# A change to a kernel

A Trainium2 kernel in Tile for eight cores. Each change is traced through the code before it is run; then its result is given, and at the end why.

## The inputs

From the reference program:

~~~python
kernel_name = 'mk_xattn_ffn_d1_seqx_r8_a23d23'
~~~

The reference program's inputs, by name, type and shape, before any split over the cores:

~~~text
x: bfloat16 [32, 64, 128]
ctx_1024: bfloat16 [32, 64, 128]
fside_BxSx3_0: bfloat16 [32, 64, 3]
L0_xattn_Wq: bfloat16 [128, 128]
L0_xattn_bq: bfloat16 [128]
L0_xattn_Wk: bfloat16 [128, 128]
L0_xattn_bk: bfloat16 [128]
L0_xattn_Wv: bfloat16 [128, 128]
L0_xattn_bv: bfloat16 [128]
L0_xattn_Wo: bfloat16 [128, 128]
L0_xattn_bo: bfloat16 [128]
L0_xattn_dist_emb: bfloat16 [33, 16]
L0_ffn_gate_wi: bfloat16 [128, 512]
L0_ffn_gate_bi: bfloat16 [512]
L0_ffn_gate_wo: bfloat16 [512, 128]
L0_ffn_gate_bo: bfloat16 [128]
L0_ffn_exp_wi: bfloat16 [8, 128, 512]
L0_ffn_exp_bi: bfloat16 [8, 512]
L0_ffn_exp_wo: bfloat16 [8, 512, 128]
L0_ffn_exp_bo: bfloat16 [8, 128]
~~~

## The kernel

This version passes the check below.

~~~python
import math
import ml_dtypes
import numpy as np
from concourse import bass, mybir
BF = mybir.dt.bfloat16
F32 = mybir.dt.float32
ACTF = mybir.ActivationFunctionType
ALU = mybir.AluOpType
AX = mybir.AxisListType
SELU_L = 1.0507009873554805
SELU_A = 1.6732632423543772
NB = 4
L = 64
D = 128
H = 16
HD = 8
E = 8
F = 512
FC = 4
NTOK = NB * L
def input_shard_spec():
    ax = ("core_a", "core_b", "hbm")
    return {
        "x": (ax, None, None),
        "ctx_1024": (ax, None, None),
        "fside_BxSx3_0": (ax, None, None),
    }
def _consts():
    p = np.arange(128)
    ident = np.eye(128)
    mask_h = (p[:, None] // HD == np.arange(H)[None, :]) / math.sqrt(HD)
    mask_ks = (p[:, None] // 32 == np.arange(4)[None, :])
    small = np.concatenate([ident, mask_h * 0 + (mask_h > 0), mask_ks], axis=1)
    k = np.arange(64)
    b = np.arange(32) - 16.0
    dl = np.eye(64)
    top = (dl[:, :, None] * (2 * b)[None, None, :]).reshape(64, 2048)
    bot = (-dl[:, :, None] * np.ones(32)[None, None, :]).reshape(64, 2048)
    sel = np.concatenate([top, bot], axis=0)
    bb = (p % 32) - 16.0
    colf = np.stack([bb * bb - 0.5, -100.0 * bb * bb], axis=1)
    return (small.astype(ml_dtypes.bfloat16), sel.astype(ml_dtypes.bfloat16), colf.astype(np.float32))
def bc(ap, axis, n):
    v = ap.unsqueeze(axis)
    shape = list(v.shape)
    shape[axis] = n
    return v.to_broadcast(shape)
def kernel(tc, ins, outs):
    nc = tc.nc
    out = outs[0]
    x, ctx, fs = ins["x"], ins["ctx_1024"], ins["fside_BxSx3_0"]
    small_np, sel_np, colf_np = _consts()
    small_d = nc.inline_tensor(small_np, name="c_small")
    sel_d = nc.inline_tensor(sel_np, name="c_sel")
    colf_d = nc.inline_tensor(colf_np, name="c_colf")
    with (
        tc.sbuf_pool(name="c", bufs=1) as cp,
        tc.sbuf_pool(name="w", bufs=3) as wp,
        tc.psum_pool(name="ps", bufs=2) as pp,
    ):
        fs2 = fs[:, :, :].rearrange("b k c -> b (k c)").flatten()
        pq = cp.tile([128, NB, L, 3], BF, name="pq")
        nc.sync.dma_start(out=pq[:].rearrange("p b k c -> p (b k c)"), in_=bc(fs2, 0, 128))
        pk = cp.tile([128, NB, 3], BF, name="pk")
        fsk = fs[:, :, :].rearrange("b k c -> k b c")
        nc.scalar.dma_start(out=pk[0:64], in_=fsk)
        nc.scalar.dma_start(out=pk[64:128], in_=fsk)
        xt = cp.tile([128, 2, D], BF, name="xt")
        nc.sync.dma_start(out=xt[:], in_=x[:, :, :].rearrange("(t b) s d -> (b s) t d", b=2))
        ct = cp.tile([128, 2, D], BF, name="ct")
        nc.sync.dma_start(out=ct[:], in_=ctx[:, :, :].rearrange("(t b) s d -> (b s) t d", b=2))
        small = cp.tile([128, 148], BF, name="small")
        nc.scalar.dma_start(out=small[:], in_=small_d[:, :])
        ident = small[:, 0:128]
        mask_h = small[:, 128:144]
        mask_ks = small[:, 144:148]
        wqkvo = []
        for nm in ("Wq", "Wk", "Wv", "Wo"):
            t = cp.tile([D, D], BF, name=nm)
            nc.scalar.dma_start(out=t[:], in_=ins["L0_xattn_" + nm][:, :])
            wqkvo.append(t)
        Wq, Wk, Wv, Wo = wqkvo
        bqk = cp.tile([D, 2], BF, name="bqk")
        nc.gpsimd.dma_start(out=bqk[:, 0:1], in_=ins["L0_xattn_bq"][:].unsqueeze(1))
        nc.gpsimd.dma_start(out=bqk[:, 1:2], in_=ins["L0_xattn_bk"][:].unsqueeze(1))
        brow = cp.tile([1, 2, D], BF, name="brow")
        nc.gpsimd.dma_start(out=brow[:, 0, :], in_=ins["L0_xattn_bv"][:].unsqueeze(0))
        nc.gpsimd.dma_start(out=brow[:, 1, :], in_=ins["L0_xattn_bo"][:].unsqueeze(0))
        colf = cp.tile([128, 2], F32, name="colf")
        nc.sync.dma_start(out=colf[:], in_=colf_d[:, :])
        sel = cp.tile([128, 64, 32], BF, name="sel")
        nc.sync.dma_start(out=sel[:].rearrange("p a b -> p (a b)"), in_=sel_d[:, :])
        emb = cp.tile([128, 2, H], BF, name="emb")
        de = ins["L0_xattn_dist_emb"]
        nc.sync.dma_start(out=emb[:, 1, :], in_=bc(de[32, :], 0, 128))
        for g in range(4):
            nc.sync.dma_start(out=emb[32 * g:32 * g + 32, 0, :], in_=de[0:32, :])
        gwi = cp.tile([D, F], BF, name="gwi")
        nc.scalar.dma_start(out=gwi[:], in_=ins["L0_ffn_gate_wi"][:, :])
        gwo = cp.tile([D, FC, D], BF, name="gwo")
        nc.scalar.dma_start(out=gwo[:], in_=ins["L0_ffn_gate_wo"][:, :].rearrange("(p c) h -> p c h", c=FC))
        birow = cp.tile([1, 9, F], BF, name="birow")
        nc.sync.dma_start(out=birow[:, 0:1, :], in_=ins["L0_ffn_gate_bi"][:].unsqueeze(0).unsqueeze(0))
        nc.sync.dma_start(out=birow[:, 1:9, :], in_=ins["L0_ffn_exp_bi"][:, :].unsqueeze(0))
        borow = cp.tile([1, 9, D], BF, name="borow")
        nc.sync.dma_start(out=borow[:, 0:1, :], in_=ins["L0_ffn_gate_bo"][:].unsqueeze(0).unsqueeze(0))
        nc.sync.dma_start(out=borow[:, 1:9, :], in_=ins["L0_ffn_exp_bo"][:, :].unsqueeze(0))
        ewi = cp.tile([D, E, F], BF, name="ewi")
        ewo = cp.tile([D, E, FC, D], BF, name="ewo")
        for g in range(4):
            e2 = slice(2 * g, 2 * g + 2)
            nc.sync.dma_start(out=ewi[:, e2, :], in_=ins["L0_ffn_exp_wi"][e2, :, :].rearrange("e h f -> h e f"))
            nc.scalar.dma_start(out=ewo[:, e2], in_=ins["L0_ffn_exp_wo"][e2, :, :].rearrange("e (p c) h -> p e c h", c=FC))
        ones = cp.tile([1, 256], BF, name="ones")
        nc.vector.memset(ones[:], 1.0)
        mhalf = cp.tile([128, 2], F32, name="mhalf")
        nc.vector.memset(mhalf[:], -0.5)
        half = cp.tile([128, 256], F32, name="half")
        nc.vector.memset(half[:], 0.5)
        vm = cp.tile([128, NB, 8, D], BF, name="vm")
        nc.gpsimd.memset(vm[:].rearrange("p a b c -> p (a b c)"), 0.0)
        om = cp.tile([128, 8, D], BF, name="om")
        nc.gpsimd.memset(om[:].rearrange("p b c -> p (b c)"), 0.0)
        for c in range(2):
            v = om[64 * c:64 * c + 64].rearrange("p b c -> p (b c)")
            for hp in range(8):
                o = hp * D + 16 * hp + 8 * c
                nc.gpsimd.memset(v[:, o:o + 8], 1.0)
        lna = cp.tile([128, 1], F32, name="lna")
        nc.vector.memset(lna[:], math.log(SELU_A))
        dif = cp.tile([128, NB, L, 3], F32, name="dif")
        nc.vector.tensor_tensor(out=dif[:], in0=pq[:], in1=bc(pk[:], 2, L), op=ALU.subtract)
        sq = cp.tile([128, NB * L, 3], F32, name="sq")
        nc.scalar.activation(out=sq[:].rearrange("p a c -> p (a c)"), in_=dif[:].rearrange("p b k c -> p (b k c)"), func=ACTF.Square)
        s2 = cp.tile([128, 256], F32, name="s2")
        nc.vector.tensor_tensor(out=s2[:], in0=sq[:, :, 0], in1=sq[:, :, 1], op=ALU.add)
        nc.vector.tensor_tensor(out=s2[:], in0=s2[:], in1=sq[:, :, 2], op=ALU.add)
        t = cp.tile([128, 256], F32, name="t")
        nc.gpsimd.tensor_tensor(out=t[:], in0=s2[:], in1=half[:], op=ALU.pow)
        u = cp.tile([128, 256], F32, name="u")
        nc.vector.tensor_scalar(out=u[:], in0=t[:], scalar1=6.4, scalar2=32.0, op0=ALU.mult, op1=ALU.min)
        u2 = cp.tile([128, 256], F32, name="u2")
        nc.vector.tensor_scalar(out=u2[:], in0=u[:], scalar1=-0.5 + 2.0 ** -16, scalar2=8388608.0, op0=ALU.add, op1=ALU.add)
        nn = cp.tile([128, 256], BF, name="nn")
        nc.vector.tensor_scalar(out=nn[:], in0=u2[:], scalar1=-8388608.0, scalar2=-16.0, op0=ALU.add, op1=ALU.add)
        nc.vector.tensor_tensor(out=nn[64:128], in0=nn[64:128], in1=nn[64:128], op=ALU.mult)
        embd = cp.tile([128, H], BF, name="embd")
        nc.vector.tensor_tensor(out=embd[:], in0=emb[:, 0, :], in1=emb[:, 1, :], op=ALU.subtract)
        embbd = cp.tile([128, 4, H], BF, name="embbd")
        nc.vector.tensor_tensor(out=embbd[:], in0=bc(embd[:], 1, 4), in1=bc(mask_ks, 2, H), op=ALU.mult)
        def layernorm(src, dst, tag):
            st = wp.tile([128, 2, 6], F32, name="st" + tag)
            mv = wp.tile([128, 2, 2], F32, name="mv" + tag)
            for i in range(2):
                nc.vector.bn_stats(out=st[:, i, :], in_=src[:, i, :])
                nc.vector.bn_aggr(out=mv[:, i, :], in_=st[:, i, :])
            ve = wp.tile([128, 2], F32, name="ve" + tag)
            nc.vector.tensor_scalar(out=ve[:], in0=mv[:, :, 1], scalar1=1e-5, scalar2=None, op0=ALU.add)
            rs = wp.tile([128, 2], F32, name="rs" + tag)
            nc.gpsimd.tensor_tensor(out=rs[:], in0=ve[:], in1=mhalf[:], op=ALU.pow)
            for i in range(2):
                nc.vector.tensor_scalar(out=dst[:, i, :], in0=src[:, i, :], scalar1=mv[:, i, 0:1], scalar2=rs[:, i:i + 1], op0=ALU.subtract, op1=ALU.mult)
        def transpose2(src, dst):
            ps = pp.tile([128, 2, 128], BF, name="tp", tag="s")
            for i in range(2):
                nc.tensor.transpose(ps[:, i, :], src[:, i, :], ident)
            nc.scalar.copy(out=dst[:], in_=ps[:].rearrange("p a b -> p (a b)"))
        xn = cp.tile([128, 2, D], BF, name="xn")
        layernorm(xt, xn, "1")
        xnT = cp.tile([128, NTOK], BF, name="xnT")
        ctT = cp.tile([128, NTOK], BF, name="ctT")
        transpose2(ct, ctT)
        transpose2(xn, xnT)
        bqf = cp.tile([D, 2], F32, name="bqf")
        nc.vector.tensor_copy(out=bqf[:], in_=bqk[:])
        psk = pp.tile([128, NTOK], F32, name="psk", tag="s")
        nc.tensor.matmul(psk[:], lhsT=Wk[:], rhs=ctT[:], start=True, stop=True)
        kT = cp.tile([128, NB, L], BF, name="kT")
        nc.scalar.activation(out=kT[:].rearrange("p b k -> p (b k)"), in_=psk[:], func=ACTF.Identity, bias=bqf[:, 1:2])
        kTm = cp.tile([128, NB, L, H], BF, name="kTm")
        for b in range(NB):
            eng = nc.gpsimd if b % 2 else nc.vector
            eng.tensor_tensor(out=kTm[:, b], in0=bc(kT[:, b, :], 2, H), in1=bc(mask_h, 1, L), op=ALU.mult)
        psq = pp.tile([128, NTOK], F32, name="psq", tag="s")
        nc.tensor.matmul(psq[:], lhsT=Wq[:], rhs=xnT[:], start=True, stop=True)
        qT = cp.tile([128, NTOK], BF, name="qT")
        nc.vector.tensor_scalar(out=qT[:], in0=psq[:], scalar1=bqf[:, 0:1], scalar2=1.0 / math.sqrt(HD), op0=ALU.add, op1=ALU.mult)
        for b in range(NB):
            psv = pp.tile([128, D], F32, name="psv", tag="s")
            ctb = wp.tile([128, 2, L], BF, name="ctb")
            nc.vector.tensor_copy(out=ctb[:], in_=bc(ctT[:, L * b:L * b + L], 1, 2))
            nc.tensor.matmul(psv[:], lhsT=ctb[:].rearrange("p a b -> p (a b)"), rhs=Wv[:], start=True, stop=False)
            nc.tensor.matmul(psv[:], lhsT=ones[:, 0:128], rhs=brow[:, 0, :], start=False, stop=True)
            for c in range(2):
                dst = vm[64 * c:64 * c + 64, b].rearrange("p a b -> p (a b)")
                dst = bass.AP(tensor=dst.tensor, offset=dst.offset + 8 * c, ap=[list(dst.ap[0]), [D + 16, 8], [1, 8]])
                srcv = psv[64 * c:64 * c + 64, :].rearrange("p (hp two d) -> p hp two d", two=2, d=8)[:, :, c, :]
                nc.vector.tensor_copy(out=dst, in_=srcv)
        S = []
        for pr in range(2):
            s = pp.tile([128, L, H], F32, name="S", tag="big")
            S.append(s)
            for kh in range(2):
                for hb in range(2):
                    b = 2 * pr + hb
                    nc.tensor.matmul(
                        s[64 * hb:64 * hb + 64, 32 * kh:32 * kh + 32, :].rearrange("p k h -> p (k h)"),
                        lhsT=qT[:, L * b:L * b + L],
                        rhs=kTm[:, b, 32 * kh:32 * kh + 32, :].rearrange("p k h -> p (k h)"),
                        start=True, stop=False, skip_group_check=True)
        for j2 in range(8):
            ps = pp.tile([128, 2, 256], F32, name="selp", tag="sel")
            oh = wp.tile([128, 2, 256], BF, name="oh")
            for jj in range(2):
                j = 2 * j2 + jj
                nc.tensor.matmul(ps[:, jj, :], lhsT=sel[:, 4 * j:4 * j + 4, :].rearrange("p a b -> p (a b)"), rhs=nn[:], start=True, stop=True)
            if j2 % 2 == 0:
                nc.scalar.activation(out=oh[:], in_=ps[:], func=ACTF.Exp, scale=100.0, bias=colf[:, 1:2])
            else:
                nc.vector.tensor_scalar(out=oh[:], in0=ps[:], scalar1=colf[:, 0:1], scalar2=None, op0=ALU.is_ge)
            for jj in range(2):
                j = 2 * j2 + jj
                for pr in range(2):
                    nc.tensor.matmul(
                        S[pr][:, 4 * j:4 * j + 4, :].rearrange("p k h -> p (k h)"),
                        lhsT=oh[:, jj, 128 * pr:128 * pr + 128],
                        rhs=embbd[:].rearrange("p a h -> p (a h)"),
                        start=False, stop=False, skip_group_check=True)
        oT = cp.tile([128, NTOK], BF, name="oT")
        for pr in range(2):
            s = S[pr]
            nm = wp.tile([128, H], BF, name="nm")
            nc.vector.tensor_reduce(out=nm[:], in_=s[:].rearrange("p k h -> p h k"), axis=AX.X, op=ALU.max, negate=True)
            for kh in range(2):
                nc.tensor.matmul(
                    s[:, 32 * kh:32 * kh + 32, :].rearrange("p k h -> p (k h)"),
                    lhsT=ident, rhs=bc(nm[:], 1, 32), start=False, stop=True, skip_group_check=True)
            P = wp.tile([128, H, L], BF, name="P")
            nc.scalar.activation(out=P[:], in_=s[:].rearrange("p k h -> p h k"), func=ACTF.Exp)
            pt = pp.tile([128, 8, 128], BF, name="pt", tag="sel")
            for hp in range(8):
                nc.tensor.transpose(pt[:, hp, :], P[:, 2 * hp:2 * hp + 2, :].rearrange("p a b -> p (a b)"), ident)
            pT = wp.tile([128, 8, 128], BF, name="pT")
            nc.vector.tensor_copy(out=pT[:, 0:4], in_=pt[:, 0:4])
            nc.scalar.copy(out=pT[:, 4:8], in_=pt[:, 4:8])
            po = pp.tile([128, 2, 128], F32, name="po", tag="s")
            for hp in range(8):
                nc.tensor.matmul(po[:, 1, :], lhsT=om[:, hp, :], rhs=pT[:, hp, :], start=(hp == 0), stop=(hp == 7))
            for hb in range(2):
                for hp in range(8):
                    nc.tensor.matmul(po[:, 0, 64 * hb:64 * hb + 64], lhsT=vm[:, 2 * pr + hb, hp, :], rhs=pT[:, hp, 64 * hb:64 * hb + 64], start=(hp == 0), stop=(hp == 7))
            rc = wp.tile([128, 128], F32, name="rc")
            nc.vector.reciprocal(out=rc[:], in_=po[:, 1, :])
            nc.vector.tensor_tensor(out=oT[:, 128 * pr:128 * pr + 128], in0=po[:, 0, :], in1=rc[:], op=ALU.mult)
        x1 = cp.tile([128, 2, D], F32, name="x1")
        pw = pp.tile([128, 2, D], F32, name="pw", tag="s")
        for i in range(2):
            nc.tensor.matmul(pw[:, i, :], lhsT=oT[:, 128 * i:128 * i + 128], rhs=Wo[:], start=True, stop=False)
            nc.tensor.matmul(pw[:, i, :], lhsT=ones[:, 0:128], rhs=brow[:, 1, :], start=False, stop=True)
        nc.vector.tensor_tensor(out=x1[:], in0=pw[:], in1=xt[:], op=ALU.add)
        yn = cp.tile([128, 2, D], BF, name="yn")
        layernorm(x1, yn, "2")
        ynT = cp.tile([128, NTOK], BF, name="ynT")
        transpose2(yn, ynT)
        bos = cp.tile([1, 9, D], BF, name="bos")
        nc.gpsimd.tensor_scalar(out=bos[:].rearrange("p a b -> p (a b)"), in0=borow[:].rearrange("p a b -> p (a b)"), scalar1=1.0 / SELU_L, scalar2=None, op0=ALU.mult)
        def ffn(e, wi, wo):
            ph = pp.tile([128, FC, NTOK], F32, name="ph", tag="big")
            bi = birow[:, e, :].rearrange("p (f c) -> p f c", c=FC)
            wv = wi.rearrange("p (f c) -> p f c", c=FC)
            for c in range(FC):
                nc.tensor.matmul(ph[:, c, :], lhsT=wv[:, :, c], rhs=ynT[:], start=True, stop=False)
                nc.tensor.matmul(ph[:, c, :], lhsT=bi[:, :, c], rhs=ones[:], start=False, stop=True)
            ex = wp.tile([128, FC, NTOK], BF, name="ex")
            nc.scalar.activation(out=ex[:], in_=ph[:], func=ACTF.Exp, bias=lna[:])
            em = wp.tile([128, FC, NTOK], BF, name="em")
            nc.gpsimd.tensor_scalar(out=em[:], in0=ex[:], scalar1=SELU_A, scalar2=-SELU_A, op0=ALU.min, op1=ALU.add)
            hh = wp.tile([128, FC, NTOK], BF, name="hh")
            nc.vector.scalar_tensor_tensor(out=hh[:], in0=ph[:], scalar=0.0, in1=em[:], op0=ALU.max, op1=ALU.add)
            po = pp.tile([128, 2, D], F32, name="pfo", tag="s")
            for i in range(2):
                for c in range(FC):
                    nc.tensor.matmul(po[:, i, :], lhsT=hh[:, c, 128 * i:128 * i + 128], rhs=wo[:, c, :], start=(c == 0), stop=False)
                nc.tensor.matmul(po[:, i, :], lhsT=ones[:, 0:128], rhs=bos[:, e, :], start=False, stop=True)
            return po
        pg = ffn(0, gwi[:], gwo[:])
        m8 = cp.tile([128, 2, 8], F32, name="m8")
        for i in range(2):
            nc.vector.max(out=m8[:, i, :], in_=pg[:, i, :])
        den = cp.tile([128, 2], F32, name="den")
        nc.vector.tensor_tensor(out=den[:], in0=m8[:, :, 0], in1=m8[:, :, 1], op=ALU.add)
        rden = cp.tile([128, 2], F32, name="rden")
        nc.vector.reciprocal(out=rden[:], in_=den[:])
        we = cp.tile([128, 2, 8], F32, name="we")
        for i in range(2):
            nc.vector.tensor_scalar(out=we[:, i, :], in0=pg[:, i, 0:8], scalar1=m8[:, i, 1:2], scalar2=rden[:, i:i + 1], op0=ALU.is_ge, op1=ALU.mult)
            nc.vector.scalar_tensor_tensor(out=we[:, i, :], in0=pg[:, i, 0:8], scalar=SELU_L, in1=we[:, i, :], op0=ALU.mult, op1=ALU.mult)
        acc = x1
        for e in range(E):
            po = ffn(e + 1, ewi[:, e, :], ewo[:, e])
            if e == E - 1:
                nacc = cp.tile([128, 2, D], BF, name="y")
            else:
                nacc = wp.tile([128, 2, D], F32, name="acc")
            for i in range(2):
                nc.vector.scalar_tensor_tensor(out=nacc[:, i, :], in0=po[:, i, :], scalar=we[:, i, e:e + 1], in1=acc[:, i, :], op0=ALU.mult, op1=ALU.add)
            acc = nacc
        every = cp.tile([128, 8, 2 * D], BF, name="every")
        with tc.collective(replica_groups=[list(range(8))], shared_outs=[every[:]], sems=1) as cc:
            (recv,) = cc.sems
            cc.remote_dma_broadcast_einops(every[:], acc[:].rearrange("p a b -> p (a b)"), remote_sem=recv, repeat="R p f -> S p R f")
            cc.wait_inc(recv, 16, acquire=[every[:]])
        ov = out[:, :, :].rearrange("(r t b) s d -> (b s) r t d", r=8, b=2)
        nc.sync.dma_start(out=ov, in_=every[:].rearrange("p r (t d) -> p r t d", t=2))
~~~

## The check

Each version is built for the chip and then run in the instruction-level simulator with its race detector on. The run must end, and the outputs must be finite and agree with the reference within bounds. A version can fail by a data race, a semaphore race, a deadlock, NaN or inf, wrong values, a read of memory that it has not written, or a refusal by the build. The simulator fills memory that was never written with NaN and refuses most reads of bytes that still belong to an earlier tile. Tile gives a tile its slot at its first write; tiles of one tag take their slots in the order in which the code first writes them, while other ready work may be reordered; a deadlock over slots is found when the kernel is built.

## Change 1, to the kernel above

~~~diff
--- before.py
+++ after.py
@@ -38,7 +38,8 @@
     bot = (-dl[:, :, None] * np.ones(32)[None, None, :]).reshape(64, 2048)
     sel = np.concatenate([top, bot], axis=0)
     bb = (p % 32) - 16.0
-    colf = np.stack([bb * bb - 0.5, -100.0 * bb * bb], axis=1)
+    h4 = (p[:, None] // HD) % 4 == np.arange(4)[None, :]
+    colf = np.concatenate([(bb * bb - 0.5)[:, None], (-100.0 * bb * bb)[:, None], h4], axis=1)
     return (small.astype(ml_dtypes.bfloat16), sel.astype(ml_dtypes.bfloat16), colf.astype(np.float32))
 def bc(ap, axis, n):
     v = ap.unsqueeze(axis)
@@ -59,73 +60,73 @@
         tc.psum_pool(name="ps", bufs=2) as pp,
     ):
         fs2 = fs[:, :, :].rearrange("b k c -> b (k c)").flatten()
+        fsk = fs[:, :, :].rearrange("b k c -> k b c")
         pq = cp.tile([128, NB, L, 3], BF, name="pq")
-        nc.sync.dma_start(out=pq[:].rearrange("p b k c -> p (b k c)"), in_=bc(fs2, 0, 128))
         pk = cp.tile([128, NB, 3], BF, name="pk")
-        fsk = fs[:, :, :].rearrange("b k c -> k b c")
-        nc.scalar.dma_start(out=pk[0:64], in_=fsk)
-        nc.scalar.dma_start(out=pk[64:128], in_=fsk)
         xt = cp.tile([128, 2, D], BF, name="xt")
-        nc.sync.dma_start(out=xt[:], in_=x[:, :, :].rearrange("(t b) s d -> (b s) t d", b=2))
         ct = cp.tile([128, 2, D], BF, name="ct")
-        nc.sync.dma_start(out=ct[:], in_=ctx[:, :, :].rearrange("(t b) s d -> (b s) t d", b=2))
         small = cp.tile([128, 148], BF, name="small")
-        nc.scalar.dma_start(out=small[:], in_=small_d[:, :])
-        ident = small[:, 0:128]
-        mask_h = small[:, 128:144]
-        mask_ks = small[:, 144:148]
-        wqkvo = []
-        for nm in ("Wq", "Wk", "Wv", "Wo"):
-            t = cp.tile([D, D], BF, name=nm)
-            nc.scalar.dma_start(out=t[:], in_=ins["L0_xattn_" + nm][:, :])
-            wqkvo.append(t)
-        Wq, Wk, Wv, Wo = wqkvo
+        colf = cp.tile([128, 6], F32, name="colf")
+        Wq, Wk, Wv, Wo = [cp.tile([D, D], BF, name=n) for n in ("Wq", "Wk", "Wv", "Wo")]
+        sel = cp.tile([128, 64, 32], BF, name="sel")
+        emb = cp.tile([128, 2, H], BF, name="emb")
         bqk = cp.tile([D, 2], BF, name="bqk")
-        nc.gpsimd.dma_start(out=bqk[:, 0:1], in_=ins["L0_xattn_bq"][:].unsqueeze(1))
-        nc.gpsimd.dma_start(out=bqk[:, 1:2], in_=ins["L0_xattn_bk"][:].unsqueeze(1))
         brow = cp.tile([1, 2, D], BF, name="brow")
-        nc.gpsimd.dma_start(out=brow[:, 0, :], in_=ins["L0_xattn_bv"][:].unsqueeze(0))
-        nc.gpsimd.dma_start(out=brow[:, 1, :], in_=ins["L0_xattn_bo"][:].unsqueeze(0))
-        colf = cp.tile([128, 2], F32, name="colf")
-        nc.sync.dma_start(out=colf[:], in_=colf_d[:, :])
-        sel = cp.tile([128, 64, 32], BF, name="sel")
-        nc.sync.dma_start(out=sel[:].rearrange("p a b -> p (a b)"), in_=sel_d[:, :])
-        emb = cp.tile([128, 2, H], BF, name="emb")
-        de = ins["L0_xattn_dist_emb"]
-        nc.sync.dma_start(out=emb[:, 1, :], in_=bc(de[32, :], 0, 128))
-        for g in range(4):
-            nc.sync.dma_start(out=emb[32 * g:32 * g + 32, 0, :], in_=de[0:32, :])
         gwi = cp.tile([D, F], BF, name="gwi")
-        nc.scalar.dma_start(out=gwi[:], in_=ins["L0_ffn_gate_wi"][:, :])
         gwo = cp.tile([D, FC, D], BF, name="gwo")
-        nc.scalar.dma_start(out=gwo[:], in_=ins["L0_ffn_gate_wo"][:, :].rearrange("(p c) h -> p c h", c=FC))
         birow = cp.tile([1, 9, F], BF, name="birow")
-        nc.sync.dma_start(out=birow[:, 0:1, :], in_=ins["L0_ffn_gate_bi"][:].unsqueeze(0).unsqueeze(0))
-        nc.sync.dma_start(out=birow[:, 1:9, :], in_=ins["L0_ffn_exp_bi"][:, :].unsqueeze(0))
         borow = cp.tile([1, 9, D], BF, name="borow")
-        nc.sync.dma_start(out=borow[:, 0:1, :], in_=ins["L0_ffn_gate_bo"][:].unsqueeze(0).unsqueeze(0))
-        nc.sync.dma_start(out=borow[:, 1:9, :], in_=ins["L0_ffn_exp_bo"][:, :].unsqueeze(0))
         ewi = cp.tile([D, E, F], BF, name="ewi")
         ewo = cp.tile([D, E, FC, D], BF, name="ewo")
+        de = ins["L0_xattn_dist_emb"]
+        def flat2(ap):
+            return ap[:, :, :].rearrange("b s d -> (b s d)").rearrange("(p f) -> p f", p=128)
+        ld = nc.sync.dma_start
+        nc.scalar.dma_start(out=pk[0:64], in_=fsk)
+        ld(out=pq[:].rearrange("p b k c -> p (b k c)"), in_=bc(fs2, 0, 128))
+        nc.scalar.dma_start(out=pk[64:128], in_=fsk)
+        ld(out=ct[:].rearrange("p a b -> p (a b)"), in_=flat2(ctx))
+        ld(out=small[:], in_=small_d[:, :])
+        ld(out=xt[:].rearrange("p a b -> p (a b)"), in_=flat2(x))
+        ld(out=Wk[:], in_=ins["L0_xattn_Wk"][:, :])
+        ld(out=Wq[:], in_=ins["L0_xattn_Wq"][:, :])
+        ld(out=colf[:], in_=colf_d[:, :])
+        ld(out=sel[:].rearrange("p a b -> p (a b)"), in_=sel_d[:, :])
+        ld(out=Wv[:], in_=ins["L0_xattn_Wv"][:, :])
+        ld(out=Wo[:], in_=ins["L0_xattn_Wo"][:, :])
+        ld(out=gwi[:], in_=ins["L0_ffn_gate_wi"][:, :])
+        ld(out=gwo[:], in_=ins["L0_ffn_gate_wo"][:, :].rearrange("(p c) h -> p c h", c=FC))
+        ld(out=birow[:, 1:9, :], in_=ins["L0_ffn_exp_bi"][:, :].unsqueeze(0))
+        ld(out=borow[:, 1:9, :], in_=ins["L0_ffn_exp_bo"][:, :].unsqueeze(0))
+        for g in range(2):
+            e2 = slice(4 * g, 4 * g + 4)
+            ld(out=ewi[:, e2, :], in_=ins["L0_ffn_exp_wi"][e2, :, :].rearrange("e h f -> h e f"))
+            ld(out=ewo[:, e2], in_=ins["L0_ffn_exp_wo"][e2, :, :].rearrange("e (p c) h -> p e c h", c=FC))
+        gld = nc.gpsimd.dma_start
+        gld(out=bqk[:, 1:2], in_=ins["L0_xattn_bk"][:].unsqueeze(1))
+        gld(out=bqk[:, 0:1], in_=ins["L0_xattn_bq"][:].unsqueeze(1))
         for g in range(4):
-            e2 = slice(2 * g, 2 * g + 2)
-            nc.sync.dma_start(out=ewi[:, e2, :], in_=ins["L0_ffn_exp_wi"][e2, :, :].rearrange("e h f -> h e f"))
-            nc.scalar.dma_start(out=ewo[:, e2], in_=ins["L0_ffn_exp_wo"][e2, :, :].rearrange("e (p c) h -> p e c h", c=FC))
+            gld(out=emb[32 * g:32 * g + 32, 0, :], in_=de[0:32, :])
+        gld(out=emb[:, 1, :], in_=bc(de[32, :], 0, 128))
+        gld(out=brow[:, 0, :], in_=ins["L0_xattn_bv"][:].unsqueeze(0))
+        gld(out=brow[:, 1, :], in_=ins["L0_xattn_bo"][:].unsqueeze(0))
+        gld(out=birow[:, 0:1, :], in_=ins["L0_ffn_gate_bi"][:].unsqueeze(0).unsqueeze(0))
+        gld(out=borow[:, 0:1, :], in_=ins["L0_ffn_gate_bo"][:].unsqueeze(0).unsqueeze(0))
+        ident = small[:, 0:128]
+        mask_ks = small[:, 144:148]
         ones = cp.tile([1, 256], BF, name="ones")
         nc.vector.memset(ones[:], 1.0)
         mhalf = cp.tile([128, 2], F32, name="mhalf")
         nc.vector.memset(mhalf[:], -0.5)
-        half = cp.tile([128, 256], F32, name="half")
-        nc.vector.memset(half[:], 0.5)
         vm = cp.tile([128, NB, 8, D], BF, name="vm")
-        nc.gpsimd.memset(vm[:].rearrange("p a b c -> p (a b c)"), 0.0)
+        nc.gpsimd.memset(vm[:].rearrange("p a b c -> p (a b c)").bitcast(F32), 0.0)
         om = cp.tile([128, 8, D], BF, name="om")
-        nc.gpsimd.memset(om[:].rearrange("p b c -> p (b c)"), 0.0)
+        nc.vector.memset(om[:].rearrange("p b c -> p (b c)").bitcast(F32), 0.0)
+        def diag(t, off, c):
+            v = t[64 * c:64 * c + 64]
+            return bass.AP(tensor=v.tensor, offset=v.offset + off + 8 * c, ap=[list(v.ap[0]), [D + 16, 8], [1, 8]])
         for c in range(2):
-            v = om[64 * c:64 * c + 64].rearrange("p b c -> p (b c)")
-            for hp in range(8):
-                o = hp * D + 16 * hp + 8 * c
-                nc.gpsimd.memset(v[:, o:o + 8], 1.0)
+            nc.vector.memset(diag(om, 0, c), 1.0)
         lna = cp.tile([128, 1], F32, name="lna")
         nc.vector.memset(lna[:], math.log(SELU_A))
         dif = cp.tile([128, NB, L, 3], F32, name="dif")
@@ -136,13 +137,13 @@
         nc.vector.tensor_tensor(out=s2[:], in0=sq[:, :, 0], in1=sq[:, :, 1], op=ALU.add)
         nc.vector.tensor_tensor(out=s2[:], in0=s2[:], in1=sq[:, :, 2], op=ALU.add)
         t = cp.tile([128, 256], F32, name="t")
-        nc.gpsimd.tensor_tensor(out=t[:], in0=s2[:], in1=half[:], op=ALU.pow)
-        u = cp.tile([128, 256], F32, name="u")
-        nc.vector.tensor_scalar(out=u[:], in0=t[:], scalar1=6.4, scalar2=32.0, op0=ALU.mult, op1=ALU.min)
+        nc.scalar.activation(out=t[:], in_=s2[:], func=ACTF.Sqrt, scale=40.96)
+        dummy = cp.tile([1, 1], F32, name="dummy")
+        nc.scalar.activation(out=dummy[:], in_=t[0:1, 0:1], func=ACTF.Exp, scale=0.0)
         u2 = cp.tile([128, 256], F32, name="u2")
-        nc.vector.tensor_scalar(out=u2[:], in0=u[:], scalar1=-0.5 + 2.0 ** -16, scalar2=8388608.0, op0=ALU.add, op1=ALU.add)
+        nc.vector.tensor_scalar(out=u2[:], in0=t[:], scalar1=32.0, scalar2=-0.5 + 2.0 ** -13, op0=ALU.min, op1=ALU.add)
         nn = cp.tile([128, 256], BF, name="nn")
-        nc.vector.tensor_scalar(out=nn[:], in0=u2[:], scalar1=-8388608.0, scalar2=-16.0, op0=ALU.add, op1=ALU.add)
+        nc.vector.tensor_scalar(out=nn[:], in0=u2[:], scalar1=8388608.0, scalar2=-8388624.0, op0=ALU.add, op1=ALU.add)
         nc.vector.tensor_tensor(out=nn[64:128], in0=nn[64:128], in1=nn[64:128], op=ALU.mult)
         embd = cp.tile([128, H], BF, name="embd")
         nc.vector.tensor_tensor(out=embd[:], in0=emb[:, 0, :], in1=emb[:, 1, :], op=ALU.subtract)
@@ -160,11 +161,14 @@
             nc.gpsimd.tensor_tensor(out=rs[:], in0=ve[:], in1=mhalf[:], op=ALU.pow)
             for i in range(2):
                 nc.vector.tensor_scalar(out=dst[:, i, :], in0=src[:, i, :], scalar1=mv[:, i, 0:1], scalar2=rs[:, i:i + 1], op0=ALU.subtract, op1=ALU.mult)
-        def transpose2(src, dst):
+        def transpose2(src, dst, order=True):
             ps = pp.tile([128, 2, 128], BF, name="tp", tag="s")
             for i in range(2):
                 nc.tensor.transpose(ps[:, i, :], src[:, i, :], ident)
-            nc.scalar.copy(out=dst[:], in_=ps[:].rearrange("p a b -> p (a b)"))
+            if order:
+                nc.scalar.copy(out=dst[:].rearrange("p (t a) -> p t a", a=2), in_=ps[:].rearrange("p a t -> p t a"))
+            else:
+                nc.scalar.copy(out=dst[:], in_=ps[:].rearrange("p a b -> p (a b)"))
         xn = cp.tile([128, 2, D], BF, name="xn")
         layernorm(xt, xn, "1")
         xnT = cp.tile([128, NTOK], BF, name="xnT")
@@ -175,57 +179,61 @@
         nc.vector.tensor_copy(out=bqf[:], in_=bqk[:])
         psk = pp.tile([128, NTOK], F32, name="psk", tag="s")
         nc.tensor.matmul(psk[:], lhsT=Wk[:], rhs=ctT[:], start=True, stop=True)
-        kT = cp.tile([128, NB, L], BF, name="kT")
-        nc.scalar.activation(out=kT[:].rearrange("p b k -> p (b k)"), in_=psk[:], func=ACTF.Identity, bias=bqf[:, 1:2])
-        kTm = cp.tile([128, NB, L, H], BF, name="kTm")
-        for b in range(NB):
-            eng = nc.gpsimd if b % 2 else nc.vector
-            eng.tensor_tensor(out=kTm[:, b], in0=bc(kT[:, b, :], 2, H), in1=bc(mask_h, 1, L), op=ALU.mult)
+        kb4 = cp.tile([128, 4], F32, name="kb4")
+        nc.vector.tensor_scalar(out=kb4[:], in0=colf[:, 2:6], scalar1=bqf[:, 1:2], scalar2=None, op0=ALU.mult)
+        kT4 = cp.tile([128, NTOK, 4], BF, name="kT4")
+        for h in range(4):
+            if h % 2 == 0:
+                nc.vector.tensor_scalar(out=kT4[:, :, h], in0=psk[:], scalar1=bqf[:, 1:2], scalar2=colf[:, 2 + h:3 + h], op0=ALU.add, op1=ALU.mult)
+            else:
+                nc.scalar.activation(out=kT4[:, :, h], in_=psk[:], func=ACTF.Identity, scale=colf[:, 2 + h:3 + h], bias=kb4[:, h:h + 1])
         psq = pp.tile([128, NTOK], F32, name="psq", tag="s")
         nc.tensor.matmul(psq[:], lhsT=Wq[:], rhs=xnT[:], start=True, stop=True)
         qT = cp.tile([128, NTOK], BF, name="qT")
         nc.vector.tensor_scalar(out=qT[:], in0=psq[:], scalar1=bqf[:, 0:1], scalar2=1.0 / math.sqrt(HD), op0=ALU.add, op1=ALU.mult)
+        psv = pp.tile([128, NB, D], F32, name="psv", tag="s")
         for b in range(NB):
-            psv = pp.tile([128, D], F32, name="psv", tag="s")
-            ctb = wp.tile([128, 2, L], BF, name="ctb")
-            nc.vector.tensor_copy(out=ctb[:], in_=bc(ctT[:, L * b:L * b + L], 1, 2))
-            nc.tensor.matmul(psv[:], lhsT=ctb[:].rearrange("p a b -> p (a b)"), rhs=Wv[:], start=True, stop=False)
-            nc.tensor.matmul(psv[:], lhsT=ones[:, 0:128], rhs=brow[:, 0, :], start=False, stop=True)
             for c in range(2):
-                dst = vm[64 * c:64 * c + 64, b].rearrange("p a b -> p (a b)")
-                dst = bass.AP(tensor=dst.tensor, offset=dst.offset + 8 * c, ap=[list(dst.ap[0]), [D + 16, 8], [1, 8]])
-                srcv = psv[64 * c:64 * c + 64, :].rearrange("p (hp two d) -> p hp two d", two=2, d=8)[:, :, c, :]
+                pv = psv[64 * c:64 * c + 64, b, :]
+                nc.tensor.matmul(pv, lhsT=ctT[:, L * b:L * b + L], rhs=Wv[:], start=True, stop=False)
+                nc.tensor.matmul(pv, lhsT=ones[:, 0:64], rhs=brow[:, 0, :], start=False, stop=True)
+        for c in range(2):
+            d1 = vm[64 * c:64 * c + 64]
+            dst = bass.AP(tensor=d1.tensor, offset=d1.offset + 8 * c, ap=[list(d1.ap[0]), [8 * D, NB], [D + 16, 8], [1, 8]])
+            srcv = psv[64 * c:64 * c + 64].rearrange("p b (hp two d) -> p b hp two d", two=2, d=8)[:, :, :, c, :]
+            if c == 0:
                 nc.vector.tensor_copy(out=dst, in_=srcv)
-        S = []
-        for pr in range(2):
-            s = pp.tile([128, L, H], F32, name="S", tag="big")
-            S.append(s)
-            for kh in range(2):
-                for hb in range(2):
-                    b = 2 * pr + hb
-                    nc.tensor.matmul(
-                        s[64 * hb:64 * hb + 64, 32 * kh:32 * kh + 32, :].rearrange("p k h -> p (k h)"),
-                        lhsT=qT[:, L * b:L * b + L],
-                        rhs=kTm[:, b, 32 * kh:32 * kh + 32, :].rearrange("p k h -> p (k h)"),
-                        start=True, stop=False, skip_group_check=True)
-        for j2 in range(8):
-            ps = pp.tile([128, 2, 256], F32, name="selp", tag="sel")
-            oh = wp.tile([128, 2, 256], BF, name="oh")
-            for jj in range(2):
-                j = 2 * j2 + jj
-                nc.tensor.matmul(ps[:, jj, :], lhsT=sel[:, 4 * j:4 * j + 4, :].rearrange("p a b -> p (a b)"), rhs=nn[:], start=True, stop=True)
-            if j2 % 2 == 0:
+            else:
+                nc.scalar.copy(out=dst, in_=srcv)
+        S = [pp.tile([128, L, H], F32, name="S", tag="big") for _ in range(2)]
+        for g in range(4):
+            for pr in range(2):
+                for kh in range(2):
+                    for hb in range(2):
+                        b = 2 * pr + hb
+                        k0 = L * b + 32 * kh
+                        nc.tensor.matmul(
+                            S[pr][64 * hb:64 * hb + 64, 32 * kh:32 * kh + 32, 4 * g:4 * g + 4],
+                            lhsT=qT[32 * g:32 * g + 32, L * b:L * b + L],
+                            rhs=kT4[32 * g:32 * g + 32, k0:k0 + 32, :].rearrange("p k h -> p (k h)"),
+                            start=True, stop=False, skip_group_check=True)
+        for st in range(8):
+            pr, jq = st // 4, st % 4
+            ps = pp.tile([128, 4, 128], F32, name="selp", tag="sel")
+            oh = wp.tile([128, 4, 128], BF, name="oh")
+            for jj in range(4):
+                j = 4 * jq + jj
+                nc.tensor.matmul(ps[:, jj, :], lhsT=sel[:, 4 * j:4 * j + 4, :].rearrange("p a b -> p (a b)"), rhs=nn[:, 128 * pr:128 * pr + 128], start=True, stop=True)
+            if st in (0, 2, 4, 5, 7):
                 nc.scalar.activation(out=oh[:], in_=ps[:], func=ACTF.Exp, scale=100.0, bias=colf[:, 1:2])
             else:
                 nc.vector.tensor_scalar(out=oh[:], in0=ps[:], scalar1=colf[:, 0:1], scalar2=None, op0=ALU.is_ge)
-            for jj in range(2):
-                j = 2 * j2 + jj
-                for pr in range(2):
-                    nc.tensor.matmul(
-                        S[pr][:, 4 * j:4 * j + 4, :].rearrange("p k h -> p (k h)"),
-                        lhsT=oh[:, jj, 128 * pr:128 * pr + 128],
-                        rhs=embbd[:].rearrange("p a h -> p (a h)"),
-                        start=False, stop=False, skip_group_check=True)
+            for jj in range(4):
+                j = 4 * jq + jj
+                nc.tensor.matmul(
+                    S[pr][:, 4 * j:4 * j + 4, :].rearrange("p k h -> p (k h)"),
+                    lhsT=oh[:, jj, :], rhs=embbd[:].rearrange("p a h -> p (a h)"),
+                    start=False, stop=False, skip_group_check=True)
         oT = cp.tile([128, NTOK], BF, name="oT")
         for pr in range(2):
             s = S[pr]
@@ -250,20 +258,20 @@
                 for hp in range(8):
                     nc.tensor.matmul(po[:, 0, 64 * hb:64 * hb + 64], lhsT=vm[:, 2 * pr + hb, hp, :], rhs=pT[:, hp, 64 * hb:64 * hb + 64], start=(hp == 0), stop=(hp == 7))
             rc = wp.tile([128, 128], F32, name="rc")
-            nc.vector.reciprocal(out=rc[:], in_=po[:, 1, :])
-            nc.vector.tensor_tensor(out=oT[:, 128 * pr:128 * pr + 128], in0=po[:, 0, :], in1=rc[:], op=ALU.mult)
+            nc.scalar.copy(out=rc[:], in_=po[:, 1, :])
+            nc.vector.tensor_tensor(out=oT[:, 128 * pr:128 * pr + 128], in0=po[:, 0, :], in1=rc[:], op=ALU.divide)
         x1 = cp.tile([128, 2, D], F32, name="x1")
         pw = pp.tile([128, 2, D], F32, name="pw", tag="s")
         for i in range(2):
-            nc.tensor.matmul(pw[:, i, :], lhsT=oT[:, 128 * i:128 * i + 128], rhs=Wo[:], start=True, stop=False)
+            nc.tensor.matmul(pw[:, i, :], lhsT=oT[:].rearrange("p (t two) -> p two t", two=2)[:, i, :], rhs=Wo[:], start=True, stop=False)
             nc.tensor.matmul(pw[:, i, :], lhsT=ones[:, 0:128], rhs=brow[:, 1, :], start=False, stop=True)
         nc.vector.tensor_tensor(out=x1[:], in0=pw[:], in1=xt[:], op=ALU.add)
         yn = cp.tile([128, 2, D], BF, name="yn")
         layernorm(x1, yn, "2")
         ynT = cp.tile([128, NTOK], BF, name="ynT")
-        transpose2(yn, ynT)
+        transpose2(yn, ynT, order=False)
         bos = cp.tile([1, 9, D], BF, name="bos")
-        nc.gpsimd.tensor_scalar(out=bos[:].rearrange("p a b -> p (a b)"), in0=borow[:].rearrange("p a b -> p (a b)"), scalar1=1.0 / SELU_L, scalar2=None, op0=ALU.mult)
+        nc.vector.tensor_scalar(out=bos[:].rearrange("p a b -> p (a b)"), in0=borow[:].rearrange("p a b -> p (a b)"), scalar1=1.0 / SELU_L, scalar2=None, op0=ALU.mult)
         def ffn(e, wi, wo):
             ph = pp.tile([128, FC, NTOK], F32, name="ph", tag="big")
             bi = birow[:, e, :].rearrange("p (f c) -> p f c", c=FC)
@@ -274,7 +282,7 @@
             ex = wp.tile([128, FC, NTOK], BF, name="ex")
             nc.scalar.activation(out=ex[:], in_=ph[:], func=ACTF.Exp, bias=lna[:])
             em = wp.tile([128, FC, NTOK], BF, name="em")
-            nc.gpsimd.tensor_scalar(out=em[:], in0=ex[:], scalar1=SELU_A, scalar2=-SELU_A, op0=ALU.min, op1=ALU.add)
+            nc.vector.tensor_scalar(out=em[:], in0=ex[:], scalar1=SELU_A, scalar2=-SELU_A, op0=ALU.min, op1=ALU.add)
             hh = wp.tile([128, FC, NTOK], BF, name="hh")
             nc.vector.scalar_tensor_tensor(out=hh[:], in0=ph[:], scalar=0.0, in1=em[:], op0=ALU.max, op1=ALU.add)
             po = pp.tile([128, 2, D], F32, name="pfo", tag="s")
@@ -310,5 +318,5 @@
             (recv,) = cc.sems
             cc.remote_dma_broadcast_einops(every[:], acc[:].rearrange("p a b -> p (a b)"), remote_sem=recv, repeat="R p f -> S p R f")
             cc.wait_inc(recv, 16, acquire=[every[:]])
-        ov = out[:, :, :].rearrange("(r t b) s d -> (b s) r t d", r=8, b=2)
-        nc.sync.dma_start(out=ov, in_=every[:].rearrange("p r (t d) -> p r t d", t=2))
+        ov = out[:, :, :].rearrange("b s d -> (b s d)").rearrange("(r p f) -> p r f", r=8, p=128)
+        nc.sync.dma_start(out=ov, in_=every[:])
~~~

### Trace

1. The hunks, in the diff's order.
 - `_consts`: `colf` becomes [128, 6], with four 0/1 columns `h4`.
 - Loads: queues move; `ct` and `xt` are loaded flat by `flat2`; `mask_h`, `half` and `u` go.
 - Memsets: `vm` and `om` are zeroed as F32, and the ones of `om` go through `diag`.
 - Distance: `Sqrt` on ScalarE replaces the pow; `u2` and `nn` regroup the rounding.
 - `transpose2` gains a token reorder.
 - Keys: `kT` and `kTm` give way to `kT4`, [128, 256, 4].
 - Values: one `psv` of 4×128 F32, 2048 B, one bank of tag `s`.
 - Scores: four K=32 matmuls per block, by `g`; the bias loop goes by `st`.
 - Tail: divide, strided `oT`, engine moves, flat output.

2. Does the flat layout keep tokens straight? `flat2` views 4·64·128 = 32768 elements as 128 rows of 256, so partition p holds tokens 2p and 2p+1, at index a. The transpose puts token 2p+a at `ps[:, a, p]`, and `"p a t -> p t a"` copies it to column 2p+a: columns 0, 1, ..., 255 are tokens in order, and batch b is columns 64b to 64b+63. Later `oT[:].rearrange("p (t two) -> p two t", two=2)[:, i, :]` picks tokens 2p+i, which match `xt[:, i]`. `ynT` with `order=False` keeps i·128+p, as `hh[:, c, 128 * i:...]` expects. The output view `(r p f)` has the same 256 elements per partition.

3. Are all loads still present? `pk`, `pq`, `ct`, `xt`, `small`, four W, `colf`, `sel`, gate and expert weights, both parts of `birow` and `borow`, `bqk`, `brow` and five `emb` writes are all issued before use; expert groups 0:4 and 4:8 cover E=8. `mask_h` has no remaining reader. Tile draws the waits.

4. Are the hand-built patterns inside their tensors? `diag` starts at partition 64c and element 8c, steps 144 eight times and takes runs of 8: the last element is 8+7·144+7 = 1023, inside 1024. For `vm` the extra dim steps 8·128 = 1024 four times, last 3072+1023 = 4095 of 4096. Dim 0 stays the row step. Zeroing precedes both, as overlapping writes. The F32 views have even bf16 counts.

5. Does the bin arithmetic survive? `Sqrt` with scale 40.96 gives 6.4·distance. At the cap, 32−0.5+2^-13 plus 2^23 rounds to 2^23+32, and −8388624 leaves 16, which matches no b in −16..15, so `emb[32]` is the base, as before. At distance 0, −0.5+2^-13+2^23 lies just under 2^23, where spacing is 0.5: the nearest value to 8388607.50012 is 8388607.5. Then `nn` would be −16.5 rather than −16.

6. Step 5 needs checking against the old code, since −0.5+2^-16 plus 2^23 lands on the same 0.5 grid: also 8388607.5, hence −16.5. For such a diagonal the square is 272.25 and the selector 2b·n−n² peaks equally at −16 and −17; against b=−16 it gives 528−272.25 = 255.75, over b²−0.5 = 255.5, so `is_ge` holds. Exp gives exp(−25), about zero. The old code mixed both forms by j; the new one does so by `st`, which changes which pairs meet each form. Diagonal bins could therefore change under Exp for other keys; this is a small possible difference on few entries, already tolerated for half the keys, and not the ground of the forecast.

7. Are the new key operands right? Partition d has head d//8 = 4g+h, with g = d//32 and `h4` selecting h. VectorE computes (psk+bias)·mask; ScalarE computes mask·psk+bias·mask through `kb4`. Both give the masked key. Rows 32g..32g+31 thus contract only heads 4g..4g+3, and output columns 4g..4g+3 per key are the right place. The operands start at partitions 0, 32, 64, 96, and 32 keys × 4 heads = 128 columns on both sides.

8. Is `psv` safe with several groups in one bank? Each (b, c) has `start=True`, then the bias with `start=False, stop=True`, before the next group begins. A later start clears bits, not data, and no closed group is added to again. The four `selp` matmuls per bank are each start and stop, hence also closed.

9. Do the score groups stay open across another start in the same bank and quadrants? `S[pr]` is 64·16·4 = 4096 B, two banks; `kh` picks the bank (32·16·4 = 2048 B) and `hb` picks two quadrants. Run pr=0, kh=0, hb=0. At g=0 the matmul has `start=True, stop=False` and writes heads 0..3 of 32 keys, setting those 128 columns' bits. Seven matmuls go elsewhere. At g=1 the same bank and quadrants get `start=True` again. The Trainium skill's PSUM page states that a start clears the bits of the whole 2 KiB bank over the quadrants written, whichever columns are written. So heads 0..3 lose their bits; g=2 clears 4..7, g=3 clears 8..11. After g=3 only heads 12..15 have bits set; the data remains.

10. What meets those bits next? At st=0, jj=0 the bias matmul writes `S[0][:, 0:4, :]`, all 16 heads, with `start=False`. Heads 12..15 add; heads 0..11 are overwritten by the distance bias, and q·k is gone. A middle trip, st=3, jj=0, writes keys 48..51 in the kh=1 bank likewise; the last, st=7, jj=3, writes keys 60..63 of `S[1]`. Every key of both pairs gets this once. The later `nm` subtraction adds properly, so softmax is finite, on wrong logits for 12 of 16 heads. In the old code each bank and quadrant pair had exactly one start, covering all 512 columns. `skip_group_check=True` mutes the group check.

11. Could row tiles collide first? Different `g` are different row tiles writing one bank × quadrant, which that page calls unsafe when concurrent. Seven matmuls separate repeats on the same half bank, and TensorE matmuls complete in program order; overlap is possible rather than shown.

12. Remaining places. `rc` is copied by ScalarE and divided with one PSUM input, legal. `em` and `bos` move to VectorE with SBUF operands. `dummy` has one writer. PSUM stays at 2+2+4 = 8 banks, and both `S` tiles take `big` before `ph`.

13. Weighing: the cleared bits are certain on every schedule; the row-tile overlap is only possible. The forecast is finite but wrong output, unless scores are small enough to hide inside the bounds.

Verdict before the run: it gives wrong values (chance of passing: 17 in 100).

### Result

The version failed with a data race.

~~~text
concourse.bass_interp.WorkerRaceCondition: Worker process crashed during simulation: 1 (exit code 1), 2 (exit code 1), 3 (exit code 1), 4 (exit code 1), 5 (exit code 1), 6 (exit code 1), 7 (exit code 1), 8 (exit code 1)
Worker 1 raised bass_rust.PsumBankConflict: PSUM bank conflict (core 0): PE WRITE(S_243) and the earlier PE WRITE(S_243) both use PSUM bank 2, partitions 0-31, and nothing orders them: the earlier instruction is PE instruction #86 and engine PE is only synchronized with PE instructions through #52. PSUM collision: two Tensor Engine matmuls from different row tiles (stationary operands at SBUF partitions 0 and 32, tiling mode 32x64) write the same PSUM bank quadrant (partitions 0-63 and 0-63) without ordering. The PE array runs different row tiles of one tiling mode concurrently; on trn2 this i [cut]
Prior Instruction I-245 :  PE Matmult wait:S[Activation_88]>=9 out=[dt.float32@S_243_set:[[1024, 64], [16, 32], [1, 4]]] in=[dt.bfloat16@kT4_215_set:[[1024, 32], [1, 128]], dt.bfloat16@qT_222_set:[[256, 32], [1, 64]]] start_tensor_calc=True stop_tensor_calc=False tile_size=(32, 64) tile_position=(0, 0) ldweights=False  layer=timed_kernel
Current Instruction I-253 :  PE Matmult out=[dt.float32@S_243_set+4:[[1024, 64], [16, 32], [1, 4]]] in=[dt.bfloat16@kT4_215_set+32768:[[1024, 32], [1, 128]], dt.bfloat16@qT_222_set+8192:[[256, 32], [1, 64]]] start_tensor_calc=True stop_tensor_calc=False tile_size=(32, 64) tile_position=(32, 0) ldweights=False  layer=timed_kernel
Prior Instruction Traceback:
File "kernel.py", line 215, in kernel
nc.tensor.matmul(
Current Instruction Traceback:
File "kernel.py", line 215, in kernel_kern
~~~

## Trying a fix

Step 11 named this collision: I-245 (g=0, row tile 0) and I-253 (g=1, row tile 32) write `S_243` in bank 2, unordered. Step 9's repeated starts remain behind it. Contracting all 128 rows against a `g`-masked query, with one start per bank half, cures both and keeps `kT4`.

~~~diff
--- before.py
+++ after.py
@@ -192,4 +192,6 @@
         qT = cp.tile([128, NTOK], BF, name="qT")
         nc.vector.tensor_scalar(out=qT[:], in0=psq[:], scalar1=bqf[:, 0:1], scalar2=1.0 / math.sqrt(HD), op0=ALU.add, op1=ALU.mult)
+        qz = cp.tile([128, 4, NTOK], BF, name="qz")
+        nc.vector.tensor_tensor(out=qz[:], in0=bc(qT[:], 1, 4), in1=bc(mask_ks, 2, NTOK), op=ALU.mult)
         psv = pp.tile([128, NB, D], F32, name="psv", tag="s")
         for b in range(NB):
@@ -215,7 +217,7 @@
                         nc.tensor.matmul(
                             S[pr][64 * hb:64 * hb + 64, 32 * kh:32 * kh + 32, 4 * g:4 * g + 4],
-                            lhsT=qT[32 * g:32 * g + 32, L * b:L * b + L],
-                            rhs=kT4[32 * g:32 * g + 32, k0:k0 + 32, :].rearrange("p k h -> p (k h)"),
-                            start=True, stop=False, skip_group_check=True)
+                            lhsT=qz[:, g, L * b:L * b + L],
+                            rhs=kT4[:, k0:k0 + 32, :].rearrange("p k h -> p (k h)"),
+                            start=(g == 0), stop=False, skip_group_check=True)
         for st in range(8):
             pr, jq = st // 4, st % 4
~~~

Every score matmul now spans all rows, so no two row tiles share a bank. `mask_ks` zeroes the other 96 query rows, leaving heads 4g..4g+3. The g=0 start clears each bank half once; later groups overwrite clear columns, and the bias adds. `qz` costs 2048 bytes per partition. The starts rely on queue order. A bound missed through the new square root is the other risk. Chance of passing: 83 in 100.

The patched version stopped with an error in the simulator.

~~~text
concourse.bass_interp.WorkerFailure: Worker process crashed during simulation: 1 (exit code 1), 2 (exit code 1), 3 (exit code 1), 4 (exit code 1), 5 (exit code 1), 6 (exit code 1), 7 (exit code 1), 8 (exit code 1)
Worker 1 raised NotImplementedError: DVE TensorTensor wait:S[Activation_88]>=17 out=[dt.bfloat16@oT_367_set:[[256, 128], [1, 128]]] in=[dt.float32@po_386_set:[[256, 128], [1, 128]], dt.float32@rc_411_set:[[128, 128], [1, 128]]] op=AluOpType.divide  update:S[DVE_88]++1 layer=timed_kernel: divide has no VectorE implementation on trn2 (neuron-cc rejects it); use GpSimd
(The other workers' errors are in this exception's `raised`, and on stderr.)
~~~

### A second try, on top of the first

The row-tile message is gone and the run now reaches the attention tail, so the first fault is cured and another that it hid shows. The stopped instruction writes `oT` from `po` and `rc` with `op=AluOpType.divide` on DVE, which the message says has no VectorE implementation on trn2. Change 1 set this off by replacing the reciprocal and multiply with `rc` copied by ScalarE and `op=ALU.divide`; step 12 checked only that one input lay in PSUM. This is the only printed divide. GpSimd, which the message offers, cannot read `po` in PSUM, as the Trainium skill's PSUM page states. A repair must therefore form the quotient from supported operations. The ScalarE copy stays; VectorE inverts `rc` in SBUF and multiplies `po[:, 0, :]` by it, both operations that the passing kernel already ran.

~~~diff
--- before.py
+++ after.py
@@ -262,5 +262,6 @@
             rc = wp.tile([128, 128], F32, name="rc")
             nc.scalar.copy(out=rc[:], in_=po[:, 1, :])
-            nc.vector.tensor_tensor(out=oT[:, 128 * pr:128 * pr + 128], in0=po[:, 0, :], in1=rc[:], op=ALU.divide)
+            nc.vector.reciprocal(out=rc[:], in_=rc[:])
+            nc.vector.tensor_tensor(out=oT[:, 128 * pr:128 * pr + 128], in0=po[:, 0, :], in1=rc[:], op=ALU.mult)
         x1 = cp.tile([128, 2, D], F32, name="x1")
         pw = pp.tile([128, 2, D], F32, name="pw", tag="s")
~~~

Both replacement operations ran on VectorE in the passing kernel, and Tile orders copy, reciprocal and multiply through `rc`. No tile or slot is added. The softmax sums in `po[:, 1, :]` are positive, so the reciprocal is finite. What remains untested is the numeric result: score bits through the single g=0 start, and bins near whole numbers after the square root. The arithmetic of both holds in the code, so passing is likely. Chance of passing: 87 in 100.

The patched version passed the check.

The pass confirms both repairs together in the simulator, though the patched version was not run on a chip; no run isolates the score starts. The patch cures both faults: one row tile, and a quotient VectorE can form. It gives up the K=32 contraction and the single divide, and adds `qz`. With the reciprocal back, it could read `po[:, 1, :]` directly, without the ScalarE copy into `rc`.

## Why change 1 failed

The Trainium skill's PSUM page decides it: TensorE writes from different row tiles to one bank × quadrant need synchronization that software must supply, and disjoint columns do not help. Before the change, every score matmul contracted over all 128 partitions, so there was one row tile.

The second fault is a rule that the second message states: VectorE has no divide on trn2. The reciprocal and multiply had kept to operations that it has.

On a chip, overlapping writes of this width raise `PSUM_COLLISION`. Seven matmuls, issued and completed in order, stand between this pair, so whether they would overlap is not settled.

The trace in hindsight. The facts of step 11 hold, but it drew too little from them. It found the pair, then closed with "overlap is possible rather than shown", resting on "TensorE matmuls complete in program order". The detector needs an ordering, not an overlap in time, and Tile gives two TensorE accesses to one bank of one tile, with no other engine's access between them, nothing beyond queue order. The operands starting at partitions 0 and 32 in step 7 already showed different row tiles, so a report was to be expected. Step 13 went wrong: it ranked the pair below step 9 because overlap was only possible, and so forecast wrong values instead of a race.

Step 9's fault is real by the PSUM page, though no run shows it alone. The patched version has `start=(g == 0)` and lacks it.

Step 12 called the division by `rc` legal because it has one PSUM input. It did not ask whether VectorE has the operation; the first try's run showed that it has not.

Step 6 also goes wrong after its −16.5. It kept 272.25, but `nn` is BF, where spacing is 2 there, so the square is 272. The selector gives 528 − 272 = 256, and `Exp` gives exp(0) = 1: both forms select −16.

To carry over. When a change slices matmul operands at 32-partition offsets, check whether different row tiles of one tiling mode write one PSUM bank and quadrant; disjoint columns and queue order do not make that safe. Check separately that no matmul there has `start=True` while an earlier group in that bank and quadrant is still to be added to. When a change brings in a new ALU operation, check that the engine has it, not only that its operands lie where the engine can read.
